# A change to a kernel

A Trainium2 kernel in raw Bass. Each change is traced through the code before it is run; then its result is given, and at the end why.

## The inputs

From the reference program:

~~~python
kernel_name = 'mk_decoder_postln_d2_seqx_r8_72f971'
~~~

The reference program's inputs, by name, type and shape:

~~~text
x: float32 [8, 256, 128]
ctx_1024: float32 [8, 256, 128]
L0_attn_wq: float32 [128, 128]
L0_attn_wk: float32 [128, 128]
L0_attn_wv: float32 [128, 128]
L0_attn_wo: float32 [128, 128]
L0_attn_Aq: float32 [128, 8]
L0_attn_Bq: float32 [8, 128]
L0_attn_Av: float32 [128, 8]
L0_attn_Bv: float32 [8, 128]
L0_xattn_W_Q: float32 [128, 128]
L0_xattn_b_Q: float32 [128]
L0_xattn_W_K: float32 [128, 128]
L0_xattn_b_K: float32 [128]
L0_xattn_W_V: float32 [128, 128]
L0_xattn_b_V: float32 [128]
L0_xattn_W_O: float32 [128, 128]
L0_xattn_b_O: float32 [128]
L0_ffn_weight_q: int8 [128, 128]
L0_ffn_weight_scale: float32 [128]
L0_ffn_bias: float32 [128]
L1_attn_Wq: float32 [128, 128]
L1_attn_Wk: float32 [128, 128]
L1_attn_Wv: float32 [128, 128]
L1_attn_Wb: float32 [128, 4]
L1_attn_conv_q_w: float32 [128, 4]
L1_attn_conv_k_w: float32 [128, 4]
L1_attn_conv_v_w: float32 [128, 4]
L1_attn_fir_short_w: float32 [4, 32, 5]
L1_attn_fir_long_w: float32 [4, 32, 64]
L1_attn_mlp_w1: float32 [144, 128]
L1_attn_mlp_b1: float32 [128]
L1_attn_mlp_w2: float32 [128, 4]
L1_attn_mlp_b2: float32 [4]
L1_attn_log_temp: float32 [4, 1]
L1_attn_o_norm_w: float32 [32]
L1_attn_Wo: float32 [128, 128]
L1_xattn_Wq: float32 [128, 128]
L1_xattn_bq: float32 [128]
L1_xattn_Wk: float32 [128, 128]
L1_xattn_bk: float32 [128]
L1_xattn_Wv: float32 [128, 128]
L1_xattn_bv: float32 [128]
L1_xattn_Wo: float32 [128, 128]
L1_xattn_bo: float32 [128]
L1_ffn_Wg: float32 [128, 16]
L1_ffn_bg: float32 [16]
L1_ffn_bias: float32 [16]
L1_ffn_W1: float32 [16, 128, 256]
L1_ffn_b1: float32 [16, 256]
L1_ffn_W2: float32 [16, 256, 128]
L1_ffn_b2: float32 [16, 128]
~~~

## The kernel

This version passes the check below. Parts that the changes do not touch are left out, as marked.

~~~python
from contextlib import ExitStack
import concourse.bass as bass
import numpy as np
from concourse import mybir
F32 = mybir.dt.float32
BF16 = mybir.dt.bfloat16
I32 = mybir.dt.int32
ACT = mybir.ActivationFunctionType
ALU = mybir.AluOpType
AX = mybir.AxisListType
P = 128
B, S = 8, 256
GB = 2
G = B // GB
T = GB * S
NT = T // P
# ... lines 17 to 63 left out
PER = {}
# ... lines 65 to 81 left out
def decoder(nc, A, out):
    ctx = ExitStack()
    with ctx:
        def sb(name, shape, dt=F32, life=None):
            return (life or ctx).enter_context(nc.sbuf_tensor(name, shape, dt))
        sems = {}
        def sem(name):
            name = STEPS[name][0] if name in STEPS else name
            if name not in sems:
                sems[name] = ctx.enter_context(nc.semaphore("s_" + name.replace(".", "_")))
            return sems[name]
        def at(name, i, n):
            if name not in STEPS:
                return sem(name), i.value(PER[name], n)
            kind, earlier = STEPS[name]
            return sem(name), i.value(PER[kind], n + earlier + BEFORE.get(kind, 0))
        def stage(kind, prefix, counts):
            for signal, n in counts.items():
                shared = f"{kind}.{signal}"
                STEPS[f"{prefix}.{signal}"] = (shared, PER.get(shared, 0))
                STAGE[f"{prefix}.{signal}"] = n
                PER[shared] = PER.get(shared, 0) + n
        bkA = ctx.enter_context(nc.psum_tensor("bkA", [P, 2, 512], F32))
        bkB = ctx.enter_context(nc.psum_tensor("bkB", [P, 2, 2, 512], F32))
        bkC = ctx.enter_context(nc.psum_tensor("bkC", [P, 512], F32))
        bkD = ctx.enter_context(nc.psum_tensor("bkD", [P, 512], F32))
# ... lines 108 to 122 left out
        ident = w("ident")
# ... lines 124 to 146 left out
        lnv = sb("lnv", [P, NT])
        r0 = sb("r0", [P, NT])
# ... lines 149 to 153 left out
        xs = sb("xs", [P, NT])
# ... lines 155 to 286 left out
        def attention_dve(dve, p, i, rope, causal, bias):
            def rc(name):
                return w(name).rearrange("p (o s) -> p o s", o=1).to_broadcast([P, GB, S])
            for n in range(2):
                bank = bkA if n == 0 else bkB[:, 0]
                if rope:
# ... lines 293 to 296 left out
                    nc.vector.tensor_tensor(v3(rt[:, 1, :]), v3(bank[:, 1, :]), rc("rope_s"), ALU.mult).then_inc(sem(f"{p}.rot"), 1)
# ... lines 298 to 300 left out
                else:
                    dve.wait_ge(*at(f"{p}.proj", i, n + 1))
                    b = w(f"{p}_bq" if n == 0 else f"{p}_bk")
                    nc.vector.tensor_scalar(qf[:, n, :], bank[:, 0, :], b, None, ALU.add).then_inc(sem(f"{p}.rot"), 1)
# ... lines 305 to 313 left out
            def max_parts(b):
# ... lines 315 to 320 left out
                nc.vector.tensor_tensor(mr[:, 0], m, mx16[:, :, :, 0:8], ALU.subtract).then_inc(s, 1)
# ... lines 322 to 324 left out
                nc.vector.tensor_tensor(mr[:, 1], mr[:, 0], mx16[:, :, :, 8:16], ALU.subtract).then_inc(s, 1)
# ... lines 326 to 361 left out
        def attention_act(act, p, i, rope, causal):
            s1, s2 = sem(f"{p}.p1"), sem(f"{p}.p2")
            for n in range(2):
                act.wait_ge(*at(f"{p}.rot", i, (3 if rope else 1) * (n + 1)))
                nc.scalar.copy(part[:, n, 0, :], qf[:, n, :]).then_inc(s1, 1)
            act.wait_ge(*at(f"{p}.proj", i, STAGE[f"{p}.proj"]))
            nc.scalar.copy(vaug[:, :, :, 0:DH],
                           bkB[:, 1, 0, :].rearrange("k (t h d) -> k t h d", t=NT, h=H)).then_inc(sem(f"{p}.v"), 1)
            for n in range(2):
                act.wait_ge(*at(f"{p}.res", i, n + 1))
                nc.scalar.copy(part[:, n, 1, :], resid[:, n, :]).then_inc(s2, 1)
            pairs = H // 2
            for b in range(GB):
# ... lines 375 to 377 left out
                nc.scalar.mul(nmT[:, :, :].rearrange("c t q -> c (t q)"), bkA16[:, 0:S], -1.0).then_inc(sem(f"{p}.nmT"), 1)
                for j in range(pairs):
# ... lines 380 to 384 left out
                    nc.scalar.activation(pT[:, n % 2, 0:wd], bkB[:, n % 2, :, :].rearrange("k t c -> k (t c)")[:, 0:wd],
                                         ACT.Exp, scale=SCALE).then_inc(sem(f"{p}.exp"), 1)
            act.wait_ge(*at(f"{p}.oT_ps", i, 1))
            nc.scalar.copy(oT[:, :], bkD[:, :]).then_inc(sem(f"{p}.oT"), 1)
        def attention_pool(pool, p, i, rope, causal):
            for n in range(2):
                pool.wait_ge(*at(f"{p}.p1", i, n + 1))
                nc.gpsimd.tensor_tensor(resid[:, n, :], qf[:, n, :], part[:, n, 0, :], ALU.subtract).then_inc(sem(f"{p}.res"), 1)
            for n in range(2):
                pool.wait_ge(*at(f"{p}.p2", i, n + 1))
                pool.wait_ge(*at(f"{p}.res", i, n + 1))
                nc.gpsimd.tensor_tensor(part[:, n, 2, :], resid[:, n, :], part[:, n, 1, :], ALU.subtract).then_inc(sem(f"{p}.p3"), 1)
# ... lines 397 to 410 left out
        def norm_dve(dve, p, i, y_ready):
# ... lines 412 to 417 left out
            nc.vector.tensor_tensor(bdif[:, :], bst[:, :, 1], bst[:, :, 4], ALU.subtract).then_inc(s, 1)
# ... lines 419 to 424 left out
            dve.wait_ge(*at(f"{p}.r0", i, 1))
            s = sem(f"{p}.newton")
            nc.vector.scalar_tensor_tensor(out=ra[:, :], in0=var[:, :], scalar=LN_EPS, in1=r0[:, :], op0=ALU.add, op1=ALU.mult).then_inc(s, 1)
            dve.wait_ge(*at(f"{p}.newton", i, 1))
            nc.vector.tensor_tensor(rb[:, :], ra[:, :], r0[:, :], ALU.mult).then_inc(s, 1)
            dve.wait_ge(*at(f"{p}.newton", i, 2))
            nc.vector.tensor_scalar(ra[:, :], rb[:, :], -0.5, 1.5, ALU.mult, ALU.add).then_inc(s, 1)
            dve.wait_ge(*at(f"{p}.newton", i, 3))
            nc.vector.tensor_tensor(rstd[:, :], ra[:, :], r0[:, :], ALU.mult).then_inc(s, 1)
            dve.wait_ge(*at(f"{p}.newton", i, 4))
            for t in range(NT):
                nc.vector.tensor_scalar(xg[:, t, :], y[:, t, :], mean[:, t:t + 1], rstd[:, t:t + 1], ALU.subtract, ALU.mult).then_inc(sem(f"{p}.x"), 1)
        def norm_act(act, p, i, dst):
            act.wait_ge(*at(f"{p}.mv", i, 6))
            nc.scalar.activation(lnv[:, :], var[:, :], ACT.Ln, bias=eps_ln[:, :]).then_inc(sem(f"{p}.lnv"), 1)
            act.wait_ge(*at(f"{p}.lnv", i, 1))
            nc.scalar.activation(r0[:, :], lnv[:, :], ACT.Exp, scale=-0.5).then_inc(sem(f"{p}.r0"), 1)
            if dst is not None:
                act.wait_ge(*at(f"{p}.xT_ps", i, 1))
                nc.scalar.copy(dst, bkA[:, 1, :].rearrange("c (b s) -> c b s", b=GB)).then_inc(sem(f"{p}.xT"), 1)
# ... lines 445 to 452 left out
        def ffn_dve(dve, i):
# ... lines 454 to 456 left out
            nc.vector.tensor_scalar(xs[:, :], am[:, :], 1e-6, 1.0 / 127.0, ALU.max, ALU.mult).then_inc(sem("F.xs"), 1)
            dve.wait_ge(*at("F.xs", i, 1))
            nc.vector.reciprocal(rxs[:, :], xs[:, :]).then_inc(sem("F.rxs"), 1)
# ... lines 460 to 465 left out
            nc.vector.tensor_scalar(xq16[:, :, :], xq[:, :, :], MAGIC, None, ALU.subtract).then_inc(sem("F.xq"), 1)
# ... lines 467 to 473 left out
        def ffn_pool(pool, i):
            pool.wait_ge(*at("n1.x", i, NT))
            pool.wait_ge(*at("F.xq", i, 1))
            nc.gpsimd.tensor_tensor(xq[:, :, :], xg[:, :, :],
                                    w("ffn_b").rearrange("p (o c) -> p o c", o=1).to_broadcast([P, NT, P]),
                                    ALU.add).then_inc(sem("F.xb"), 1)
        def ffn_pe(pe, i):
# ... lines 481 to 485 left out
            for t in range(NT):
                mm = nc.tensor.matmul(bkA[:, 0, t * P:(t + 1) * P], xqT[:, t * P:(t + 1) * P], ffn_w16[:, :], start=True, stop=True)
            mm.then_inc(sem("F.acc"), 1)
        def ffn_act(act, i):
            act.wait_ge(*at("F.xqT_ps", i, 1))
            nc.scalar.copy(xqT[:, :], bkD16[:, 0:T]).then_inc(sem("F.xqT"), 1)
        TAPS, SHORT, LONG = 4, 5, 64
        NH, DV, BLK = 4, 32, 32
        LEVELS = 5
        NU = P // BLK
        first = ExitStack()
        xTp = sb("xTp", [P, GB, TAPS - 1 + S], life=first)
        conv_bc = sb("conv_bc", [P, TAPS, 3 * P], life=first)
        Wqkv = sb("Wqkv", [P, 3 * P], life=first)
        DW = sb("DW", [P, DCOLS], life=first)
        qkv = sb("qkv", [P, NT, 3 * P], life=first)
        sq = sb("sq", [P, NT, 2 * NH, DV], life=first)
# ... lines 503 to 531 stand in the diff
            pe.wait_ge(*at("n2.xT", i, 1))
            for t in range(NT):
                c = TAPS - 1 + (t % 2) * P
                mm = nc.tensor.matmul(bkD[:, t * NH:(t + 1) * NH], xTp[:, t // 2, c:c + P], dw("Wb"), start=True, stop=True)
            mm.then_inc(sem("D.z"), 1)
            for t in range(NT):
                for j in range(TAPS):
                    c = j + (t % 2) * P
                    mm = nc.tensor.matmul(bkB[:, t // 2, t % 2, 0:3 * P], xTp[:, t // 2, c:c + P], conv_bc[:, j, :],
                                          start=j == 0, stop=j == TAPS - 1)
            mm.then_inc(sem("D.qkv"), 1)
            pe.wait_ge(*at("D.silu", i, 1))
# ... lines 544 to 629 stand in the diff
                                    (sh_tm[:, :, :], sh_d, at("D.shc", i, 1)),
                                    (d_tm[:, :, :, :].rearrange("p b s c -> p (b s) c"), dl_d, at("D.oc", i, 2))):
                sp.wait_ge(*ready)
                sp.dma_start(dst[:, tiles, :], src).then_inc(sem("free"), 16)
        def delta_act(act, i):
            act.wait_ge(*at("D.z", i, 1))
            nc.scalar.activation(ez[:, :], bkD[:, 0:NT * NH], ACT.Exp, scale=-1.0).then_inc(sem("D.ez"), 1)
            act.wait_ge(*at("D.qkv", i, 1))
            nc.scalar.activation(qkv[:, :, :].rearrange("p (a b) c -> p a b c", a=2), bkB[:, :, :, 0:3 * P], ACT.Silu).then_inc(sem("D.silu"), 1)
# ... lines 639 to 680 stand in the diff
            dve.wait_ge(*at("D.ez", i, 1))
            nc.vector.tensor_scalar(eb[:, :], ez[:, :], 1.0, None, ALU.add).then_inc(sem("D.beta"), 1)
            dve.wait_ge(*at("D.beta", i, 1))
# ... lines 684 to 690 stand in the diff
            nc.vector.tensor_tensor(rsb[:, :], rsa[:, :], rs0[:, :], ALU.mult).then_inc(s, 1)
            dve.wait_ge(*at("D.newton", i, 2))
            nc.vector.tensor_scalar(rsa[:, :], rsb[:, :], -0.5, 1.5, ALU.mult, ALU.add).then_inc(s, 1)
            dve.wait_ge(*at("D.newton", i, 3))
            nc.vector.tensor_tensor(rn[:, :], rsa[:, :], rs0[:, :], ALU.mult).then_inc(s, 1)
            dve.wait_ge(*at("D.newton", i, 4))
# ... lines 697 to 748 stand in the diff
        c_view = A["ctx"].rearrange("(n p) c -> p n c", p=P)
        out_view = out.rearrange("(n p) c -> p n c", p=P)
        @block.sync
        def _(sp):
            for n in range(4):
                sp.dma_start(DW[32 * n:32 * n + 32, :], A["DW"][32 * n:32 * n + 32, :]).then_inc(sem("free"), 16)
            sp.dma_start(lora[:, :], A["lora"]).then_inc(s_lora, 16)
            sp.dma_start(rows[:, :], A["rows"]).then_inc(s_rows, 16)
            sp.dma_start(W[:, :], A["W"]).then_inc(s_w, 16)
            sp.dma_start(conv_bc[:, :, :], A["conv"]).then_inc(sem("load_DW"), 16)
            sp.dma_start(Wqkv[:, :], A["Wqkv"]).then_inc(sem("load_DW"), 16)
            sp.dma_start(ffn_wi[:, :], A["ffn_w"]).then_inc(s_wi, 16)
            i = Turn(sp, "first")
# ... lines 762 to 771 left out
        def _(pool):
            nc.gpsimd.memset(vaug[:, :, :, 0:DH], 0.0).then_inc(s_memset, 1)
            nc.gpsimd.memset(vaug[:, :, :, DH:DH + 1], 1.0).then_inc(s_memset, 1)
            nc.gpsimd.memset(vaug[:, :, :, DH + 1:], 0.0).then_inc(s_memset, 1)
            nc.gpsimd.memset(mx16[:, :, :, :], 0.0).then_inc(s_memset, 1)
            nc.gpsimd.memset(eps_ln[:, :], LN_EPS).then_inc(s_memset, 1)
            nc.gpsimd.memset(xTp[:, :, :], 0.0).then_inc(s_memset, 1)
# ... lines 779 to 784 stand in the diff
                attention_pool(pool, "L0", i, True, True)
                attention_pool(pool, "X0", i, False, False)
                ffn_pool(pool, i)
                delta_pool(pool, k, i)
                i.next()
        @block.vector
        def _(dve):
            dve.wait_ge(s_w, 16)
            nc.vector.tensor_copy(ident16[:, :], ident).then_inc(s_const, 1)
            for n, name in enumerate(("mask_qk", "mask_kq")):
                nc.vector.tensor_copy(mask16[:, n, :, :], w(name).rearrange("p (o c) -> p o c", o=1).to_broadcast([P, 2, P])).then_inc(s_const, 1)
            nc.vector.tensor_copy(sel16[:, :, :], w("sel").rearrange("p (g k) -> p g k", g=HG)).then_inc(s_const, 1)
            dve.wait_ge(s_wi, 16)
            nc.vector.tensor_copy(ffn_w16[:, :], ffn_wi[:, :]).then_inc(s_const, 1)
            dve.wait_ge(s_lora_mm, 1)
            for n, name in enumerate(("L0_q", "L0_qs", "L0_v")):
                nc.vector.scalar_tensor_tensor(out=w(name), in0=bkA[:, 0, n * P:(n + 1) * P], scalar=LORA_SCALE,
                                               in1=w(name), op0=ALU.mult, op1=ALU.add).then_inc(s_lora_w, 1)
# ... lines 803 to 809 stand in the diff
                attention_dve(dve, "L0", i, True, True, False)
                norm_dve(dve, "n0", i, at("L0.y", i, 1))
                attention_dve(dve, "X0", i, False, False, True)
                norm_dve(dve, "n1", i, at("X0.y", i, 1))
                ffn_dve(dve, i)
                norm_dve(dve, "n2", i, at("F.y", i, 1))
                delta_dve(dve, k, i)
# ... lines 817 to 823 stand in the diff
                nc.scalar.copy(xT[:, :], bkA[:, 0, :]).then_inc(sem("xgT"), 1)
                nc.scalar.copy(cT[:, :], bkA[:, 1, :]).then_inc(sem("cgT"), 1)
                attention_act(act, "L0", i, True, True)
                norm_act(act, "n0", i, xT[:, :].rearrange("c (b s) -> c b s", b=GB))
# ... lines 828 to 834 left out
        def _(pe):
            pe.wait_ge(s_lora, 16)
            for n, a in enumerate((0, 0, 1)):
                mm = nc.tensor.matmul(bkA[:, 0, n * P:(n + 1) * P], lora[:, a * P:(a + 1) * P],
                                      lora[:, (2 + n) * P:(3 + n) * P], start=True, stop=True)
# ... lines 840 to 846 stand in the diff
            with pe.Fori(0, G) as k:
                pe.wait_ge(*at("xg", i, 16))
                pe.wait_ge(*at("cg", i, 16))
                for t in range(NT):
                    nc.tensor.transpose(bkA[:, 0, t * P:(t + 1) * P], xg[:, t, :], ident)
                for t in range(NT):
                    mm = nc.tensor.transpose(bkA[:, 1, t * P:(t + 1) * P], cg[:, t, :], ident)
# ... lines 854 to 861 left out
        first.close()
# ... lines 863 to 865 left out
        Tz = sb("Tz", [P, 2, FC, TW], life=filt)
        V2 = sb("V2", [P, G * NT, P], life=filt)
        Vc = sb("Vc", [P, 2, G * NT, FH], life=filt)
        Vp = sb("Vp", [P, 2, G * NT, FH], life=filt)
        LL = sb("LL", [G * NT, P, P], life=filt)
        ll_d = nc.dram_tensor("long_scratch", [B * S, P], F32, kind="Internal").ap().rearrange("(n p) c -> p n c", p=P)
# ... lines 872 to 910 left out
        def _(dve):
# ... lines 912 to 920 left out
            def results(k, u):
                dve.wait_ge(*at("L.fir", i, u + 1))
                nc.vector.tensor_scalar(LL[:, :, bass.ds(k * 2 * FC + u * FH, FH)],
                                        bkB[0:G * NT, u % 2, :, :].rearrange("n a (c j) -> n j (a c)", j=P), 1.0, None, ALU.mult).then_inc(sem("L.ll"), 1)
# ... lines 925 to 990 left out
        heads = lambda a: a.rearrange("p t (h d) -> p (t h) d", d=DV)
# ... lines 992 to 996 left out
        def newton(dve, name, i, var, eps, r0_, a_, b_, out_):
# ... lines 998 to 1006 left out
        def gate_dve(dve, i):
# ... lines 1008 to 1011 left out
            nc.vector.tensor_scalar(gmean[:, :], gs1[:, :], 1.0 / DV, None, ALU.mult).then_inc(sem("G.mean"), 1)
            nc.vector.tensor_reduce(gsa[:, :], x4, AX.X, ALU.add, apply_absolute_value=True).then_inc(sem("G.abs"), 1)
            nc.vector.tensor_scalar(stat(0), tsh(gs1), 1.0 / DV, None, ALU.mult).then_inc(sem("G.st"), 1)
# ... lines 1015 to 1017 left out
            nc.vector.tensor_scalar(stat(2), tsh(gsa), 1.0 / DV, None, ALU.mult).then_inc(sem("G.st"), 1)
            dve.wait_ge(*at("G.xsq", i, 1))
            nc.vector.tensor_reduce(gss[:, :], xc[:, :, :, :].rearrange("p t s (h d) -> p (t s h) d", d=DV), AX.X, ALU.add).then_inc(sem("G.ssq"), 1)
            dve.wait_ge(*at("G.ssq", i, 1))
            dve.wait_ge(*at("G.q", i, 1))
            nc.vector.tensor_scalar(stat(1), tsh(gss), 1.0 / DV, None, ALU.mult).then_inc(sem("G.st"), 1)
# ... lines 1024 to 1026 left out
            dve.wait_ge(*at("G.r0", i, 1))
# ... lines 1028 to 1034 left out
            nc.vector.tensor_tensor(f3(la), bkC[:, 0:NS].rearrange("p (t m) -> p t m", t=NT), hb(mw("b2")), ALU.add).then_inc(s, 1)
# ... lines 1036 to 1040 left out
            nc.vector.tensor_tensor(lc[:, :, :], lb[:, :, :], col(lm[:, :]).to_broadcast([P, NT * NH, 4]), ALU.subtract).then_inc(s, 1)
# ... lines 1042 to 1046 left out
            nc.vector.tensor_tensor(la[:, :, :], le[:, :, :], col(lrec[:, :]).to_broadcast([P, NT * NH, 4]), ALU.mult).then_inc(s, 1)
# ... lines 1048 to 1137 left out
            nc.vector.tensor_tensor(rlg[:, :, :], rt0[:, :, :], rb(mw("bias")), ALU.add).then_inc(s, 1)
# ... lines 1139 to 1179 left out
        def experts_act(act, i):
            act.wait_ge(*at("M.rt", i, 4 + NT))
            nc.scalar.activation(red[:, :], rd[:, :], ACT.Exp).then_inc(sem("M.ed"), 1)
            def relu(e):
                for f in range(HID):
# ... lines 1185 to 1187 left out
                    nc.scalar.activation(hr[:, e % 2, f, :], bkB[:, e % 2, f, :], ACT.Relu,
                                         bias=mw("eb1")[:, 2 * e + f:2 * e + f + 1]).then_inc(sem("M.relu"), 1)
# ... lines 1190 to 1199 left out
        def experts_pe(pe, i):
# ... lines 1201 to 1215 left out
            def down(e):
                pe.wait_ge(*at("M.h", i, e + 1))
                for f in range(HID):
                    c = MAT["W2"][0] + (e * HID + f) * P
                    mm = nc.tensor.matmul(bkC[:, :], MW[:, c:c + P], hT[:, e % 2, f, :], start=False, stop=e == NE - 1 and f == HID - 1,
                                          skip_group_check=True)
# ... lines 1222 to 1365 left out
def _layout2(inputs):
    f = lambda n: np.asarray(inputs[n])
    D = np.zeros((P, DCOLS), np.float32)
# ... lines 1369 to 1379 left out
    short = np.zeros((P, 5, P), np.float32)
    for k in range(5):
        short[np.arange(P), k, np.arange(P)] = f("L1_attn_fir_short_w").reshape(P, 5)[:, k]
    put("short", short.reshape(P, -1))
    conv = np.concatenate([f("L1_attn_conv_q_w"), f("L1_attn_conv_k_w"), f("L1_attn_conv_v_w")]).T
    M = np.zeros((P, MCOLS), np.float32)
# ... lines 1386 to 1422 left out
~~~

## The check

Each version is built for the chip and then run in the instruction-level simulator with its race detector on. The run must end, and the outputs must be finite and agree with the reference within bounds. A version can fail by a data race, a semaphore race, a deadlock, NaN or inf, wrong values, a read of memory that it has not written, or a refusal by the build. The simulator fills memory that was never written with NaN and refuses most reads of bytes that still belong to an earlier tile.

## Change 1, to the kernel above

~~~diff
--- before.py
+++ after.py
@@ -503,29 +503,35 @@
         ez, eb, beta = (sb(n, [P, NT * NH], life=first) for n in ("ez", "eb", "beta"))
         ss, lss, rs0, rsa, rsb, rn = (sb(n, [P, NT * 2 * NH], life=first) for n in ("ss", "lss", "rs0", "rsa", "rsb", "rn"))
         qkn = sb("qkn", [P, NT, 2 * NH, DV], life=first)
-        vb = sb("vb", [P, NT, NH, DV], life=first)
-        kb = sb("kb", [P, NT, NH, DV], life=first)
-        kT = sb("kT", [P, NT, 3 * P], life=first)
+        vkb = sb("vkb", [P, NT, 2, NH, DV], life=first)
+        vb, kb = vkb[:, :, 0], vkb[:, :, 1]
+        kT = sb("kT", [P, NT, 2 * P], life=first)
+        kz = sb("kz", [P, 2, NH, P], life=first)
         MT = sb("MT", [P, NT, NH, 2 * P], life=first)
         Cm = sb("Cm", [P, 2, NT * NH, P], life=first)
         LT = sb("LT", [P, NT * NH, P], life=first)
         TTf = sb("TTf", [P, NT * NH, P], life=first)
         Tc, TcT, Xs = (sb(n, [P, NT * NH, BLK], life=first) for n in ("Tc", "TcT", "Xs"))
-        rr = sb("rr", [P, GB, NH, DV], life=first)
-        uu = sb("uu", [P, GB, NH, DV], life=first)
-        wv = sb("wv", [P, GB, NH, DV], life=first)
+        zb = qkv[:, :, 0:2 * P].rearrange("p t (a h d) -> p t a h d", a=2, h=NH)
+        uz = sq[:, :, :, :].rearrange("p t (a h) d -> p t a h d", a=2)
+        u1 = sb("u1", [P, GB, NH, DV], life=first)
+        wT = sb("wT", [P, GB, P], life=first)
         Sbd = sb("Sbd", [P, GB, P], life=first)
         vTp = sb("vTp", [P, GB, SHORT - 1 + S], life=first)
         d_tm = sb("d_tm", [P, GB, 2, P], life=first)
         sh_tm = sb("sh_tm", [P, NT, P], life=first)
         eps_l2 = sb("eps_l2", [P, 1], life=first)
-        PER.update({"D.z": 1, "D.qkv": 1, "D.ez": 1, "D.silu": 1, "D.beta": 2, "D.sq": 1, "D.ss": 1, "D.lss": 1,
-                    "D.rs0": 1, "D.newton": 4, "D.qkn": 1, "D.vkb": 2, "D.tr": NT, "D.trc": NT,
-                    "D.gram": NT, "D.msk": NT, "D.cm": LEVELS, "D.lt": 1, "D.mmX": LEVELS, "D.tc": LEVELS,
-                    "D.tcT": LEVELS, "D.expA": 2 * LEVELS, "D.expD": 2 * LEVELS, "D.xs": LEVELS - 1,
-                    "D.mmY": LEVELS - 1, "D.ks": 1, "D.r": 1, "D.u": 2 * NU, "D.uc": 2 * NU, "D.lu": 2 * (NU - 1),
-                    "D.w": 2 * (NU - 1), "D.S": 1, "D.Sbd": 1, "D.o": 2, "D.oc": 2, "D.vT": 1, "D.vTc": 1,
-                    "D.sh": 1, "D.shc": 1})
+        PER.update({"D.z": 1, "D.qkv": 1, "D.ez": 1, "D.silu": 1, "D.beta": 2, "D.sq": 1, "D.ss": 1,
+                    "D.qkn": 1, "D.vkb": 2, "D.tr": NT, "D.trc": NT, "D.kz": NT * NH,
+                    "D.gram": NT, "D.msk": NT + 1, "D.cm": LEVELS - 1, "D.lt": 1, "D.mmX": 2 * LEVELS, "D.tc": 2 * LEVELS,
+                    "D.tcT": 2 * LEVELS, "D.expA": 4 * LEVELS + 4, "D.expD": 4 * LEVELS + 4, "D.xs": 2 * (LEVELS - 1),
+                    "D.mmY": 2 * (LEVELS - 1), "D.g": NT, "D.mmZ": 2 * NU, "D.zz": 2 * (NU - 1) + 1, "D.uz": 3,
+                    "D.state": 3, "D.Sbd": 1, "D.o": 2, "D.oc": 2,
+                    "D.vT": 1, "D.vTc": 1, "D.sh": 1, "D.shc": 1})
+        half = lambda a: slice(NT * NH // 2 * a, NT * NH // 2 * (a + 1))
+        X_bank = lambda a: (bkC, bkD)[a][:, 0:NT * NH // 2 * BLK].rearrange("p (m c) -> p m c", c=BLK)
+        Y_bank = lambda a: bkB[:, 0, a, 0:NT * NH // 2 * BLK].rearrange("p (m c) -> p m c", c=BLK)
+        Z_bank = bkA[:, :, :].rearrange("p b (s a h d) -> p (b s) a h d", s=2, a=2, h=NH)
         def dw(name):
             return DW[:, DAT[name][0]:DAT[name][1]]
         def delta_pe(pe, i):
@@ -544,86 +550,94 @@
             for t in range(NT):
                 mm = nc.tensor.transpose(bkC[:, t * P:(t + 1) * P], qkv[:, t, 2 * P:3 * P], ident)
             mm.then_inc(sem("D.vT"), 1)
+            pe.wait_ge(*at("D.vTc", i, 1))
+            for t in range(NT):
+                for j in range(SHORT):
+                    c = j + (t % 2) * P
+                    mm = nc.tensor.matmul(bkD[:, t * P:(t + 1) * P], vTp[:, t // 2, c:c + P], dw("short")[:, j * P:(j + 1) * P],
+                                          start=j == 0, stop=j == SHORT - 1)
+            mm.then_inc(sem("D.sh"), 1)
             pe.wait_ge(*at("D.qkn", i, 1))
             pe.wait_ge(*at("D.vkb", i, 2))
             for t in range(NT):
                 if t >= 2:
                     pe.wait_ge(*at("D.trc", i, t - 1))
+                    pe.wait_ge(*at("D.kz", i, NH * (t - 1)))
                 for n, a in enumerate((qkn[:, t, NH:2 * NH, :], kb[:, t, :, :], qkn[:, t, 0:NH, :])):
                     mm = nc.tensor.transpose(bkA[:, t % 2, n * P:(n + 1) * P], a.rearrange("q h d -> q (h d)"), ident)
                 mm.then_inc(sem("D.tr"), 1)
             for t in range(NT):
                 pe.wait_ge(*at("D.trc", i, t + 1))
-                if t:
-                    pe.wait_ge(*at("D.msk", i, t))
+                pe.wait_ge(*at("D.kz", i, NH * (t + 1)))
+                if t >= 2:
+                    pe.wait_ge(*at("D.msk", i, t - 1))
                 for h in range(NH):
-                    r = slice(DV * h, DV * (h + 1))
-                    mm = nc.tensor.matmul(bkB[:, h // 2, h % 2, 0:2 * P], kT[r, t, 0:P], kT[r, t, P:3 * P], start=True, stop=True)
+                    mm = nc.tensor.matmul(bkB[:, t % 2, h // 2, h % 2 * 2 * P:(h % 2 + 1) * 2 * P], kz[:, t % 2, h, :], kT[:, t, :],
+                                          start=True, stop=True)
                 mm.then_inc(sem("D.gram"), 1)
-            pe.wait_ge(*at("D.vTc", i, 1))
-            for t in range(NT):
-                for j in range(SHORT):
-                    c = j + (t % 2) * P
-                    mm = nc.tensor.matmul(bkA[:, 1, t * P:(t + 1) * P], vTp[:, t // 2, c:c + P], dw("short")[:, j * P:(j + 1) * P],
-                                          start=j == 0, stop=j == SHORT - 1)
-            mm.then_inc(sem("D.sh"), 1)
             for l in range(LEVELS):
-                pe.wait_ge(*at("D.cm", i, l + 1))
-                if l:
-                    pe.wait_ge(*at("D.tc", i, l))
-                for m in range(NT * NH):
-                    rhs = dw("ident32") if l == 0 else Tc[:, m, :]
-                    mm = nc.tensor.matmul(bkC[:, m * BLK:(m + 1) * BLK], Cm[:, l % 2, m, :], rhs, start=True, stop=True)
-                mm.then_inc(sem("D.mmX"), 1)
-                if l:
-                    pe.wait_ge(*at("D.xs", i, l))
-                    pe.wait_ge(*at("D.expA", i, 2 * l))
-                    pe.wait_ge(*at("D.expD", i, 2 * l))
-                    for m in range(NT * NH):
-                        mm = nc.tensor.matmul(bkD[:, m * BLK:(m + 1) * BLK], TTf[:, m, :], Xs[:, m, :], start=True, stop=True)
+                for a in range(2):
+                    if a == 0:
+                        pe.wait_ge(*(at("D.cm", i, l) if l else at("D.msk", i, NT + 1)))
+                    if l:
+                        pe.wait_ge(*at("D.tc", i, 2 * (l - 1) + a + 1))
+                    for m in range(8):
+                        rhs = Tc[:, 8 * a + m, :] if l else dw("ident32")
+                        mm = nc.tensor.matmul(X_bank(a)[:, m, :], Cm[:, l % 2, 8 * a + m, :], rhs, start=True, stop=True)
+                    mm.then_inc(sem("D.mmX"), 1)
+                for a in range(2 if l else 0):
+                    pe.wait_ge(*at("D.xs", i, 2 * (l - 1) + a + 1))
+                    pe.wait_ge(*at("D.expA", i, 4 * (l - 1) + 2 * a + 2))
+                    pe.wait_ge(*at("D.expD", i, 4 * (l - 1) + 2 * a + 2))
+                    for m in range(8):
+                        mm = nc.tensor.matmul(Y_bank(a)[:, m, :], TTf[:, 8 * a + m, :], Xs[:, 8 * a + m, :], start=True, stop=True)
                     mm.then_inc(sem("D.mmY"), 1)
-            pe.wait_ge(*at("D.expA", i, 2 * LEVELS))
-            pe.wait_ge(*at("D.expD", i, 2 * LEVELS))
+            pe.wait_ge(*at("D.expA", i, 4 * LEVELS + 2))
+            pe.wait_ge(*at("D.expD", i, 4 * LEVELS + 2))
             pe.wait_ge(*at("D.lt", i, 1))
-            for s in range(2):
-                if s:
-                    pe.wait_ge(*at("D.Sbd", i, 1))
-                    for b in range(GB):
-                        mm = nc.tensor.matmul(bkD[:, b * P:(b + 1) * P], kT[:, 2 * b + 1, P:2 * P], Sbd[:, b, :], start=True, stop=True)
-                    mm.then_inc(sem("D.ks"), 1)
-                    pe.wait_ge(*at("D.r", i, 1))
-                for n in range(NU):
-                    if n:
-                        pe.wait_ge(*at("D.uc", i, NU * s + n))
-                        for b in range(GB):
-                            for h in range(NH):
-                                mm = nc.tensor.matmul(bkD[:, b * P + h * DV:b * P + (h + 1) * DV], LT[:, (2 * b + s) * NH + h, :],
-                                                      uu[:, b, h, :], start=True, stop=True)
-                        mm.then_inc(sem("D.lu"), 1)
-                        pe.wait_ge(*at("D.w", i, (NU - 1) * s + n))
-                    for b in range(GB):
+            for t in range(NT):
+                for h in range(NH):
+                    mm = nc.tensor.matmul(bkB[:, t // 2, t % 2, h * P:(h + 1) * P], Cm[:, 1, t * NH + h, :], LT[:, t * NH + h, :],
+                                          start=True, stop=True)
+                mm.then_inc(sem("D.g"), 1)
+            for n in range(NU):
+                for b in range(GB):
+                    if n == 0:
+                        pe.wait_ge(*at("D.expA" if b else "D.expD", i, 4 * LEVELS + 4))
+                    else:
+                        pe.wait_ge(*at("D.zz", i, 2 * (n - 1) + b + 1))
+                    for t in (2 * b, 2 * b + 1):
                         for h in range(NH):
-                            rhs = wv[:, b, h, :] if n else rr[:, b, h, :] if s else vb[:, 2 * b, h, :]
-                            mm = nc.tensor.matmul(bkC[:, b * P + h * DV:b * P + (h + 1) * DV], TTf[:, (2 * b + s) * NH + h, :],
-                                                  rhs, start=True, stop=True)
-                    mm.then_inc(sem("D.u"), 1)
-                pe.wait_ge(*at("D.uc", i, NU * (s + 1)))
-                if s == 0:
-                    for b in range(GB):
-                        mm = nc.tensor.matmul(bkD[:, b * P:(b + 1) * P], qkn[:, 2 * b, NH:2 * NH, :].rearrange("q h d -> q (h d)"),
-                                              uu[:, b, :, :].rearrange("q h d -> q (h d)"), start=True, stop=True)
-                    mm.then_inc(sem("D.S"), 1)
-                else:
-                    pe.wait_ge(*at("D.oc", i, 1))
-                for b in range(GB):
-                    t = 2 * b + s
-                    if s:
-                        nc.tensor.matmul(bkA[:, 0, b * P:(b + 1) * P], kT[:, t, 2 * P:3 * P], Sbd[:, b, :],
-                                         start=True, stop=False, skip_group_check=True)
-                    for h in range(NH):
-                        mm = nc.tensor.matmul(bkA[:, 0, b * P + h * DV:b * P + (h + 1) * DV], MT[:, t, h, P:2 * P], uu[:, b, h, :],
-                                              start=s == 0, stop=True, skip_group_check=True)
-                mm.then_inc(sem("D.o"), 1)
+                            m = t * NH + h
+                            mm = nc.tensor.matmul(Z_bank[:, t, :, h, :], (LT if n + 1 < NU else TTf)[:, m, :],
+                                                  (zb if n else vkb)[:, t, :, h, :], start=True, stop=True)
+                    mm.then_inc(sem("D.mmZ"), 1)
+            pe.wait_ge(*at("D.uz", i, 2))
+            for b in range(GB):
+                mm = nc.tensor.matmul(bkD[:, b * P:(b + 1) * P], qkn[:, 2 * b, NH:2 * NH, :].rearrange("q h d -> q (h d)"),
+                                      uz[:, 2 * b, 0, :, :].rearrange("q h d -> q (h d)"), start=True, stop=True)
+            mm.then_inc(sem("D.state"), 1)
+            for b in range(GB):
+                mm = nc.tensor.transpose(bkC[:, b * P:(b + 1) * P], uz[:, 2 * b + 1, 1, :, :].rearrange("q h d -> q (h d)"), ident)
+            mm.then_inc(sem("D.state"), 1)
+            for b in range(GB):
+                for h in range(NH):
+                    mm = nc.tensor.matmul(bkB[:, 0, 0, b * P + h * DV:b * P + (h + 1) * DV], MT[:, 2 * b, h, P:2 * P], uz[:, 2 * b, 0, h, :],
+                                          start=True, stop=True, skip_group_check=True)
+            mm.then_inc(sem("D.o"), 1)
+            pe.wait_ge(*at("D.Sbd", i, 1))
+            pe.wait_ge(*at("D.uz", i, 3))
+            for b in range(GB):
+                mm = nc.tensor.matmul(bkD[:, b * P:(b + 1) * P], wT[:, b, :], Sbd[:, b, :], start=True, stop=True)
+            mm.then_inc(sem("D.state"), 1)
+            pe.wait_ge(*at("D.zz", i, 2 * (NU - 1) + 1))
+            for b in range(GB):
+                nc.tensor.matmul(bkB[:, 0, 1, b * P:(b + 1) * P], kT[:, 2 * b + 1, P:2 * P], Sbd[:, b, :],
+                                 start=True, stop=False, skip_group_check=True)
+                for h in range(NH):
+                    mm = nc.tensor.matmul(bkB[:, 0, 1, b * P + h * DV:b * P + (h + 1) * DV], MT[:, 2 * b + 1, h, P:2 * P], u1[:, b, h, :],
+                                          start=False, stop=True, skip_group_check=True)
+            mm.then_inc(sem("D.o"), 1)
         def delta_sp(sp, k, i):
             tiles = bass.ds(k * NT, NT)
             for src, dst, ready in ((qkv[:, :, 2 * P:3 * P], v_d, at("D.silu", i, 1)), (xg[:, :, :], x3_d, at("n2.x", i, NT)),
@@ -639,42 +653,49 @@
             act.wait_ge(*at("D.vT", i, 1))
             nc.scalar.copy(vTp[:, :, SHORT - 1:], bkC[:, :].rearrange("c (b s) -> c b s", b=GB)).then_inc(sem("D.vTc"), 1)
             act.wait_ge(*at("D.ss", i, 1))
-            nc.scalar.activation(lss[:, :], ss[:, :], ACT.Ln, bias=eps_l2[:, :]).then_inc(sem("D.lss"), 1)
-            act.wait_ge(*at("D.lss", i, 1))
-            nc.scalar.activation(rs0[:, :], lss[:, :], ACT.Exp, scale=-0.5).then_inc(sem("D.rs0"), 1)
+            nc.scalar.activation(lss[:, :], ss[:, :], ACT.Ln, bias=eps_l2[:, :]).then_inc(sem("D.lnv"), 1)
+            act.wait_ge(*at("D.lnv", i, 1))
+            nc.scalar.activation(rs0[:, :], lss[:, :], ACT.Exp, scale=-0.5).then_inc(sem("D.r0"), 1)
             for t in range(NT):
                 act.wait_ge(*at("D.tr", i, t + 1))
-                nc.scalar.copy(kT[:, t, :], bkA[:, t % 2, 0:3 * P]).then_inc(sem("D.trc"), 1)
+                nc.scalar.copy(kT[:, t, :], bkA[:, t % 2, P:3 * P]).then_inc(sem("D.trc"), 1)
             for l in range(LEVELS):
-                if l:
-                    act.wait_ge(*at("D.mmX", i, l + 1))
-                    nc.scalar.copy(Xs[:, :, :], bkC[:, :].rearrange("p (m c) -> p m c", c=BLK)).then_inc(sem("D.xs"), 1)
-                act.wait_ge(*at("D.tcT", i, l + 1))
-                for k in (0, 1):
-                    r = slice(BLK * k, BLK * (k + 1))
-                    nc.scalar.copy(TTf[r, :, r], TcT[r, :, :]).then_inc(sem("D.expA"), 1)
-            for n in range(2 * NU):
-                act.wait_ge(*at("D.u", i, n + 1))
-                if n == NU:
-                    act.wait_ge(*at("D.o", i, 1))
-                nc.scalar.copy(uu[:, :, :, :], bkC[:, 0:GB * P].rearrange("p (b h d) -> p b h d", b=GB, h=NH)).then_inc(sem("D.uc"), 1)
+                for a in range(2 if l else 0):
+                    act.wait_ge(*at("D.mmX", i, 2 * l + a + 1))
+                    nc.scalar.copy(Xs[:, half(a), :], X_bank(a)).then_inc(sem("D.xs"), 1)
+                for a in range(2):
+                    act.wait_ge(*at("D.tcT", i, 2 * l + a + 1))
+                    for k in (0, 1):
+                        r = slice(BLK * k, BLK * (k + 1))
+                        nc.scalar.copy(TTf[r, half(a), r], TcT[r, half(a), :]).then_inc(sem("D.expA"), 1)
+            for k in (0, 1):
+                r = slice(BLK * k, BLK * (k + 1))
+                nc.scalar.copy(Cm[r, 1, :, r], Tc[r, :, :]).then_inc(sem("D.expA"), 1)
+            for t in (2, 3):
+                act.wait_ge(*at("D.g", i, t + 1))
+                nc.scalar.copy(LT[:, t * NH:(t + 1) * NH, :], bkB[:, t // 2, t % 2, :].rearrange("p (h c) -> p h c", h=NH)).then_inc(sem("D.expA"), 1)
+            for b in range(GB):
+                act.wait_ge(*at("D.mmZ", i, 2 * (NU - 1) + b + 1))
+                nc.scalar.copy(uz[:, 2 * b:2 * b + 2, :, :, :], Z_bank[:, 2 * b:2 * b + 2]).then_inc(sem("D.uz"), 1)
+            act.wait_ge(*at("D.state", i, 2))
+            nc.scalar.copy(wT[:, :, :], bkC[:, 0:GB * P].rearrange("p (b c) -> p b c", b=GB)).then_inc(sem("D.uz"), 1)
         def delta_pool(pool, k, i):
             pool.wait_ge(*at("D.silu", i, 1))
             qk = qkv[:, :, 0:2 * P].rearrange("p t (h d) -> p t h d", d=DV)
             nc.gpsimd.tensor_tensor(sq[:, :, :, :], qk, qk, ALU.mult).then_inc(sem("D.sq"), 1)
             bb = beta[:, :].rearrange("p (t h o) -> p t h o", h=NH, o=1).to_broadcast([P, NT, NH, DV])
             pool.wait_ge(*at("D.beta", i, 2))
-            nc.gpsimd.tensor_tensor(vb[:, :, :, :], qkv[:, :, 2 * P:3 * P].rearrange("p t (h d) -> p t h d", d=DV), bb, ALU.mult).then_inc(sem("D.vkb"), 1)
+            nc.gpsimd.tensor_tensor(vb, qkv[:, :, 2 * P:3 * P].rearrange("p t (h d) -> p t h d", d=DV), bb, ALU.mult).then_inc(sem("D.vkb"), 1)
             pool.wait_ge(*at("D.qkn", i, 1))
-            nc.gpsimd.tensor_tensor(kb[:, :, :, :], qkn[:, :, NH:2 * NH, :], bb, ALU.mult).then_inc(sem("D.vkb"), 1)
+            nc.gpsimd.tensor_tensor(kb, qkn[:, :, NH:2 * NH, :], bb, ALU.mult).then_inc(sem("D.vkb"), 1)
             A = MT[:, :, :, 0:P].rearrange("p t h c -> p (t h) c")
             def masked(out, name, done):
                 nc.gpsimd.tensor_tensor(out, A, dw(name).rearrange("p (o c) -> p o c", o=1).to_broadcast([P, NT * NH, P]),
                                         ALU.mult).then_inc(done, 1)
             pool.wait_ge(*at("D.msk", i, NT))
-            for l in range(LEVELS):
+            for l in range(1, LEVELS):
                 if l >= 2:
-                    pool.wait_ge(*at("D.mmX", i, l - 1))
+                    pool.wait_ge(*at("D.mmX", i, 2 * (l - 1)))
                 masked(Cm[:, l % 2, :, :], f"level{l}", sem("D.cm"))
             masked(LT[:, :, :], "off", sem("D.lt"))
         def delta_dve(dve, k, i):
@@ -684,7 +705,7 @@
             nc.vector.reciprocal(beta[:, :], eb[:, :]).then_inc(sem("D.beta"), 1)
             dve.wait_ge(*at("D.sq", i, 1))
             nc.vector.tensor_reduce(ss[:, :].rearrange("p (t h) -> p t h", t=NT), sq[:, :, :, :], AX.X, ALU.add).then_inc(sem("D.ss"), 1)
-            dve.wait_ge(*at("D.rs0", i, 1))
+            dve.wait_ge(*at("D.r0", i, 1))
             s = sem("D.newton")
             nc.vector.scalar_tensor_tensor(out=rsa[:, :], in0=ss[:, :], scalar=1e-6, in1=rs0[:, :], op0=ALU.add, op1=ALU.mult).then_inc(s, 1)
             dve.wait_ge(*at("D.newton", i, 1))
@@ -697,52 +718,72 @@
             nc.vector.tensor_tensor(qkn[:, :, :, :], qkv[:, :, 0:2 * P].rearrange("p t (h d) -> p t h d", d=DV),
                                     rn[:, :].rearrange("p (t h o) -> p t h o", t=NT, o=1).to_broadcast([P, NT, 2 * NH, DV]),
                                     ALU.mult).then_inc(sem("D.qkn"), 1)
-            for t in range(NT):
-                dve.wait_ge(*at("D.gram", i, t + 1))
-                nc.vector.tensor_tensor(MT[:, t, :, :], bkB[:, :, :, 0:2 * P].rearrange("p a b c -> p (a b) c"),
-                                        dw("mask2").rearrange("p (o c) -> p o c", o=1).to_broadcast([P, NH, 2 * P]),
-                                        ALU.mult).then_inc(sem("D.msk"), 1)
             dve.wait_ge(*at("D.sh", i, 1))
-            nc.vector.tensor_copy(sh_tm[:, :, :], bkA[:, 1, :].rearrange("p (t c) -> p t c", t=NT)).then_inc(sem("D.shc"), 1)
+            nc.vector.tensor_copy(sh_tm[:, :, :], bkD[:, :].rearrange("p (t c) -> p t c", t=NT)).then_inc(sem("D.shc"), 1)
+            for t in range(NT + 2):
+                if t < NT:
+                    dve.wait_ge(*at("D.tr", i, t + 1))
+                    if t >= 2:
+                        dve.wait_ge(*at("D.gram", i, t - 1))
+                    for h in range(NH):
+                        r = slice(DV * h, DV * (h + 1))
+                        nc.vector.tensor_copy(kz[r, t % 2, h, :], bkA[r, t % 2, 0:P]).then_inc(sem("D.kz"), 1)
+                if t >= 2:
+                    dve.wait_ge(*at("D.gram", i, t - 1))
+                    nc.vector.tensor_tensor(MT[:, t - 2, :, :], bkB[:, t % 2, :, :].rearrange("p a (b c) -> p (a b) c", b=2),
+                                            dw("mask2").rearrange("p (o c) -> p o c", o=1).to_broadcast([P, NH, 2 * P]),
+                                            ALU.mult).then_inc(sem("D.msk"), 1)
+            dve.wait_ge(*at("D.msk", i, NT))
+            nc.vector.tensor_tensor(Cm[:, 0, :, :], MT[:, :, :, 0:P].rearrange("p t h c -> p (t h) c"),
+                                    dw("level0").rearrange("p (o c) -> p o c", o=1).to_broadcast([P, NT * NH, P]),
+                                    ALU.mult).then_inc(sem("D.msk"), 1)
             for l in range(LEVELS):
-                if l == 0:
-                    dve.wait_ge(*at("D.mmX", i, 1))
-                    prev, new = dw("ident32").rearrange("p (o c) -> p o c", o=1).to_broadcast([P, NT * NH, BLK]), bkC
-                else:
-                    dve.wait_ge(*at("D.mmY", i, l))
-                    prev, new = Tc[:, :, :], bkD
-                nc.vector.tensor_tensor(Tc[:, :, :], prev, new[:, :].rearrange("p (m c) -> p m c", c=BLK), ALU.subtract).then_inc(sem("D.tc"), 1)
-                dve.wait_ge(*at("D.tc", i, l + 1))
-                if l:
-                    dve.wait_ge(*at("D.expA", i, 2 * l))
-                nc.vector.transpose(TcT[:, :, :].rearrange("p m c -> p (m c)"), Tc[:, :, :].rearrange("p m c -> p (m c)")).then_inc(sem("D.tcT"), 1)
-                dve.wait_ge(*at("D.tcT", i, l + 1))
-                for n in (2, 3):
-                    r = slice(BLK * n, BLK * (n + 1))
-                    nc.vector.tensor_copy(TTf[r, :, r], TcT[r, :, :]).then_inc(sem("D.expD"), 1)
-            ps = lambda bank: bank[:, 0:GB * P].rearrange("p (b h d) -> p b h d", b=GB, h=NH)
-            rows4 = lambda a, s: a.rearrange("p (b s) h d -> p s b h d", s=2)[:, s]
-            for s in range(2):
-                if s:
-                    dve.wait_ge(*at("D.ks", i, 1))
-                    nc.vector.tensor_tensor(rr[:, :, :, :], rows4(vb[:, :, :, :], 1), ps(bkD), ALU.subtract).then_inc(sem("D.r"), 1)
-                for n in range(1, NU):
-                    dve.wait_ge(*at("D.lu", i, (NU - 1) * s + n))
-                    if s:
-                        dve.wait_ge(*at("D.r", i, 1))
-                    nc.vector.tensor_tensor(wv[:, :, :, :], rr[:, :, :, :] if s else rows4(vb[:, :, :, :], 0), ps(bkD), ALU.subtract).then_inc(sem("D.w"), 1)
-                if s == 0:
-                    dve.wait_ge(*at("D.S", i, 1))
-                    nc.vector.tensor_tensor(Sbd[:, :, :], bkD[:, 0:GB * P].rearrange("p (b c) -> p b c", b=GB),
-                                            dw("heads").rearrange("p (o c) -> p o c", o=1).to_broadcast([P, GB, P]),
-                                            ALU.mult).then_inc(sem("D.Sbd"), 1)
-                dve.wait_ge(*at("D.o", i, s + 1))
-                nc.vector.tensor_copy(d_tm[:, :, s, :], bkA[:, 0, 0:GB * P].rearrange("p (b c) -> p b c", b=GB)).then_inc(sem("D.oc"), 1)
+                for a in range(2):
+                    if l == 0:
+                        dve.wait_ge(*at("D.mmX", i, a + 1))
+                        prev, new = dw("ident32").rearrange("p (o c) -> p o c", o=1).to_broadcast([P, NT * NH // 2, BLK]), X_bank(a)
+                    else:
+                        dve.wait_ge(*at("D.mmY", i, 2 * (l - 1) + a + 1))
+                        prev, new = Tc[:, half(a), :], Y_bank(a)
+                    nc.vector.tensor_tensor(Tc[:, half(a), :], prev, new, ALU.subtract).then_inc(sem("D.tc"), 1)
+                    dve.wait_ge(*at("D.tc", i, 2 * l + a + 1))
+                    if l:
+                        dve.wait_ge(*at("D.expA", i, 4 * (l - 1) + 2 * a + 2))
+                    nc.vector.transpose(TcT[:, half(a), :].rearrange("p m c -> p (m c)"),
+                                        Tc[:, half(a), :].rearrange("p m c -> p (m c)")).then_inc(sem("D.tcT"), 1)
+                    dve.wait_ge(*at("D.tcT", i, 2 * l + a + 1))
+                    for n in (2, 3):
+                        r = slice(BLK * n, BLK * (n + 1))
+                        nc.vector.tensor_copy(TTf[r, half(a), r], TcT[r, half(a), :]).then_inc(sem("D.expD"), 1)
+            for n in (2, 3):
+                r = slice(BLK * n, BLK * (n + 1))
+                nc.vector.tensor_copy(Cm[r, 1, :, r], Tc[r, :, :]).then_inc(sem("D.expD"), 1)
+            for t in (0, 1):
+                dve.wait_ge(*at("D.g", i, t + 1))
+                nc.vector.tensor_copy(LT[:, t * NH:(t + 1) * NH, :], bkB[:, t // 2, t % 2, :].rearrange("p (h c) -> p h c", h=NH)).then_inc(sem("D.expD"), 1)
+            for n in range(NU - 1):
+                for b in range(GB):
+                    dve.wait_ge(*at("D.mmZ", i, 2 * n + b + 1))
+                    nc.vector.tensor_tensor(qkv[:, 2 * b:2 * b + 2, 0:2 * P],
+                                            vkb[:, 2 * b:2 * b + 2, :, :, :].rearrange("p t a h d -> p t (a h d)"),
+                                            bkA[:, b, :].rearrange("p (t c) -> p t c", t=2), ALU.subtract).then_inc(sem("D.zz"), 1)
+            dve.wait_ge(*at("D.state", i, 1))
+            nc.vector.tensor_tensor(Sbd[:, :, :], bkD[:, 0:GB * P].rearrange("p (b c) -> p b c", b=GB),
+                                    dw("heads").rearrange("p (o c) -> p o c", o=1).to_broadcast([P, GB, P]),
+                                    ALU.mult).then_inc(sem("D.Sbd"), 1)
+            dve.wait_ge(*at("D.o", i, 1))
+            nc.vector.tensor_copy(d_tm[:, :, 0, :], bkB[:, 0, 0, 0:GB * P].rearrange("p (b c) -> p b c", b=GB)).then_inc(sem("D.oc"), 1)
+            dve.wait_ge(*at("D.state", i, 3))
+            nc.vector.tensor_tensor(u1[:, :, :, :], uz[:, :, 0, :, :].rearrange("p (b s) h d -> p s b h d", s=2)[:, 1],
+                                    bkD[:, 0:GB * P].rearrange("p (b h d) -> p b h d", b=GB, h=NH), ALU.subtract).then_inc(sem("D.zz"), 1)
+            dve.wait_ge(*at("D.o", i, 2))
+            nc.vector.tensor_copy(d_tm[:, :, 1, :], bkB[:, 0, 1, 0:GB * P].rearrange("p (b c) -> p b c", b=GB)).then_inc(sem("D.oc"), 1)
         attention_counts("L0", True)
         attention_counts("X0", False)
         for n, transposed in (("n0", True), ("n1", False), ("n2", True)):
             norm_counts(n, transposed)
-        s_w, s_rows, s_lora, s_x, s_c, s_wi = (sem(n) for n in ("load_w", "load_rows", "load_lora", "load_x", "load_c", "load_wi"))
+        stage("N", "D", {"lnv": 1, "r0": 1, "newton": 4})
+        s_w, s_rows, s_lora, s_wi = (sem(n) for n in ("load_w", "load_rows", "load_lora", "load_wi"))
         s_const, s_lora_mm, s_lora_w, s_memset = (sem(n) for n in ("const", "lora_mm", "lora_w", "memset"))
         block = first.enter_context(nc.Block())
         x_view = A["x"].rearrange("(n p) c -> p n c", p=P)
@@ -779,6 +820,7 @@
             nc.gpsimd.memset(vTp[:, :, :], 0.0).then_inc(s_memset, 1)
             nc.gpsimd.memset(TTf[:, :, :], 0.0).then_inc(s_memset, 1)
             nc.gpsimd.memset(eps_l2[:, :], 1e-6).then_inc(s_memset, 1)
+            nc.gpsimd.memset(kz[:, :, :, :], 0.0).then_inc(s_memset, 1)
             pool.wait_ge(sem("free"), 64)
             i = Turn(pool, "first")
             with pool.Fori(0, G) as k:
@@ -803,7 +845,7 @@
             dve.wait_ge(sem("load_DW"), 32)
             for j in range(TAPS):
                 nc.vector.tensor_tensor(conv_bc[:, j, :], conv_bc[:, j, :], Wqkv[:, :], ALU.mult).then_inc(s_const, 1)
-            dve.wait_ge(s_memset, 9)
+            dve.wait_ge(s_memset, 10)
             dve.wait_ge(sem("free"), 64)
             i = Turn(dve, "first")
             with dve.Fori(0, G) as k:
@@ -817,7 +859,7 @@
                 i.next()
         @block.scalar
         def _(act):
-            act.wait_ge(s_memset, 9)
+            act.wait_ge(s_memset, 10)
             i = Turn(act, "first")
             with act.Fori(0, G) as k:
                 act.wait_ge(*at("xgT_ps", i, 1))
@@ -840,7 +882,7 @@
             mm.then_inc(s_lora_mm, 1)
             pe.wait_ge(s_lora_w, 3)
             pe.wait_ge(s_rows, 16)
-            pe.wait_ge(s_memset, 9)
+            pe.wait_ge(s_memset, 10)
             pe.wait_ge(sem("free"), 64)
             pe.wait_ge(s_const, 5 + TAPS)
             i = Turn(pe, "first")
~~~

### Trace

1. The hunks, in order.
   - Buffers: `vkb` replaces `vb`/`kb`, `kT` shrinks, `kz`, `u1`, `wT` are new, and `rr`/`uu`/`wv` go. `zb` aliases `qkv[0:2P]` and `uz` aliases `sq`.
   - `PER` is renewed, with bank helpers `X_bank` (bkC, bkD), `Y_bank` (bkB[0,a]) and `Z_bank` (bkA).
   - `delta_pe`: the short filter moves to bkD; gram uses `kz`; levels split in halves; then `D.g`, `D.mmZ`, `D.state`, `D.o`.
   - `delta_act` and `delta_pool` follow suit; pool starts its masks at level 1.
   - `delta_dve`: `kz` copies, level 0 mask, halves, `zz`, `u1`.
   - `stage("N","D",...)`; `s_x`, `s_c` dropped; a tenth memset, with waits raised from 9 to 10.

2. Space. `vkb` is 4096 B, as `vb`+`kb` were. `kT` goes from 6144 to 4096, `kz` adds 4096, three 1024 B buffers go and two come. Net +1024 B per partition. The total cannot be formed; growth is small.

3. Do the counts match `PER`?
   - ACT `expA`: 5 levels × 2 halves × 2 = 20, plus 2 for Cm and 2 for LT = 24 = 4·5+4. DVE `expD`: the same 24.
   - `kz` 4×4=16, `msk` 4+1, `cm` 4 (levels 1 to 4), `mmX`, `tc`, `tcT` 10, `xs`, `mmY` 8.
   - `mmZ` 8, `zz` 6+1, `uz` 2+1, `state` 3, `o` and `oc` 2. All agree.
   - Memsets: six printed before, then vTp, TTf, eps_l2, kz: 10, matching all three waits.

4. Shared names. `D.lnv`, `D.r0`, `D.newton` now map to stage kind `N`, registered after n0, n1, n2, the order of execution. ACT alone increments the first two and DVE the third, in program order, so no foreign increment can satisfy a wait. `norm_counts` is left out.

5. Is bkD free for the early filter? ACT reads bkD in `ez`; PE writes it after `D.vTc`. ACT issues ez, silu, vTc in that order, and the Trainium skill's PSUM page states ScalarE's queue is strict FIFO, so vTc finished implies ez finished. DVE's `shc` read of bkD precedes `msk` 5, which PE awaits before `mmX` writes bkD. Ordered.

6. Can the tr/kz/gram loops block? tr t=2 needs `trc` 1 and `kz` 4; t=3 needs `trc` 2 and `kz` 8. DVE supplies 8 before its own t=2 wait on `gram` 1. Gram t=0 needs `trc` 1 and `kz` 4, so gram 1 appears. DVE t=2 gives kz 12 and msk 1, which gram t=2 needs. DVE t=3 needs gram 2, already reachable; t=4 and t=5 only mask grams 3 and 4. No cycle. Slot t%2 of `kz` is rewritten only after gram t-1, counting the gram of t-2. The rows of `kz` outside head h stay zero from the memset, so the full 128-row contraction is right.

7. Do ACT and DVE meet in one bank? `nc.scalar.copy(kT[:, t, :], bkA[:, t % 2, P:3 * P])` and `nc.vector.tensor_copy(kz[r, t % 2, h, :], bkA[r, t % 2, 0:P])` both wait only on `D.tr` t+1. ACT reads columns 128 to 383 and DVE columns 0 to 127 of the same bank, and nothing orders them. The Trainium skill's PSUM page says that two engines reading one bank and quadrant at once collide on the chip. This is a real hazard of the hardware. Neither access writes, however, the columns are disjoint, and a data race as such needs a write. PE rewrites that bank only after both `trc` and `kz`. This place stays open as far as the simulator counts read against read.

8. Levels. `mmX` l=1 a=1 waits `tc` 2, which read X_bank(1) at level 0; from l=2 the bank's ACT reader `xs` was already awaited by `mmY`. `mmY` l=1 a=0 waits `xs` 1, `expA` 2, `expD` 2; l=4 a=1 waits `xs` 8 and exp 16. DVE's TcT rewrite waits `expA` 4(l-1)+2a+2, the same half of the prior level. Cm slots: DVE fills slot 0 for level 0; pool level 2 waits `mmX` 2, level 3 waits 4, level 4 waits 6. Each slot's last reader has ended.

9. Values of the new solve. Cm slot 1 holds level 3, assumed confined to 32-blocks like the diagonal blocks `Tc` later overwrites. The mask contents are left out. `D.g` then gives Tᵀ·LT, the transpose of Loff·T. n=0 gives Loff·T·vkb and `zz` forms vkb minus it; n=1 and n=2 repeat with `zb`, giving three corrections, sufficient for four nilpotent blocks. n=3 uses `TTf`, giving T·zb. Chunk 1 subtracts w·S into `u1`, and `kT[:, 2b+1, P:2P]` is now q, as the copy skips the first 128 columns. The algebra holds.

10. LT rewriting: t=0,1 by DVE from bkB[0,*], t=2,3 by ACT from bkB[1,*], after `D.g` t+1, so the banks differ. `mmZ` n=0 waits expD 24 for b=0 and expA 24 for b=1, matching those writers. Bank b of bkA is rewritten after `zz` 2(n-1)+b+1; `zb` is rewritten after `mmZ` 2n+b+1. Ordered.

11. Aliases. `zz` writes qkv columns 0 to 255; the DMA to `v_d` reads 256 to 383. Their other readers, sq and qkn, ended long before. `uz` covers `sq`, whose reader `ss` also ended.

12. Tail. PE issues state 1, state 2 and `o` 1 before waiting `Sbd`, so DVE's `o` 1 wait cannot block. bkD is rewritten after `Sbd`. bkB[0,1] takes start=True, then start=False heads per b; the second b's start clears bits after the first b's sums are complete. bkC's last ACT reader `xs` was awaited. SP awaits `oc` 2 before the next turn; the line issuing the next `xg` load is left out.

13. Operands. Every subtract takes one PSUM input; pool touches only SBUF; quadrant slices start at 0, 32, 64, 96. Z outputs are [P,2,32] within one bank.

14. Weighing. No count, wait or value disagrees. The riskiest access is the pair of reads in step 7; neither writes and their bank's next writer waits for both, so a pass is forecast, with the data race as the alternative if reads alone count as a bank conflict.

Verdict before the run: it passes the check (chance of passing: 62 in 100).

### Result

The version failed with a data race.

~~~text
PsumBankConflict: PSUM bank conflict (core 0): Activation READ(bkA) and the earlier DVE READ(bkA) both use PSUM bank 0, partitions 0-31, and nothing orders them: the earlier instruction is DVE instruction #216 and engine Activation is only synchronized with DVE instructions through #214.
Prior Instruction I-887 : DVE TensorCopy wait:S[s_D_tr]>=R[DVE_wait_first_0] out=[dt.float32@kz_set:[[1024, 32], [1, 128]]] in=[dt.float32@bkA_set:[[1024, 32], [1, 128]]]  update:S[s_D_kz]++1
Current Instruction I-1376 : ACT TensorCopy wait:S[s_D_tr]>=R[Activation_wait_first_2] out=[dt.float32@kT_set:[[1024, 128], [1, 256]]] in=[dt.float32@bkA_set+128:[[1024, 128], [1, 256]]]  update:S[s_D_trc]++1
~~~

## Trying a fix

Step 7: the message pairs DVE's `kz` copy, first head (partitions 0-31), with ACT's `kT` copy in bank 0 of `bkA`. Both wait only on `D.tr`. ACT must also await that tile's four `D.kz` increments, the last covering the fourth quadrant.

~~~diff
--- before.py
+++ after.py
@@ -659,4 +659,5 @@
             for t in range(NT):
                 act.wait_ge(*at("D.tr", i, t + 1))
+                act.wait_ge(*at("D.kz", i, NH * (t + 1)))
                 nc.scalar.copy(kT[:, t, :], bkA[:, t % 2, P:3 * P]).then_inc(sem("D.trc"), 1)
             for l in range(LEVELS):
~~~

Each ACT read now follows all four DVE reads of its tile, and PE already awaits `D.trc` before reusing the bank. No cycle arises: `kz` of tile t needs the gram of tile t-2, hence only that earlier tile's `D.trc`. The count is 4(t+1), at most 16 as in `PER`, and DVE alone increments it. Space is unchanged. The remaining risk is a later fault in the solve, including the left-out mask values, which the first one hid. Chance of passing: 82 in 100.

The patched version passed the check.

The run confirms that waiting for `at("D.kz", i, NH * (t + 1))` orders the two reads; the patched version was not run on a chip. It cures the fault and keeps the rest of change 1. It gives up the overlap of the `kT` and `kz` copies of one tile, and for tiles 2 and 3 the `kT` copy now also follows the gram of tile t-2, for which the `kz` copies wait. The fix's words "hence only that earlier tile's `D.trc`" are false: PE issues all four tiles' transposes before the first gram, and those of tile 3 wait for `D.trc` 2 and `D.kz` 8, so the gram of tile 0 also needs the `kT` and `kz` copies of tile 1. There is still no cycle, because the copies of tiles 0 and 1 wait for no gram. "Both wait only on `D.tr`" holds for tiles 0 and 1; for tiles 2 and 3 DVE also waits for `D.gram` of tile t-2, which does not order its reads against ACT's read of tile t. The cause's "ACT must also await" is too strong: DVE waiting for `at("D.trc", i, t + 1)` before its copies would order them as well.

## Why change 1 failed

The rule that decides the case is the one on the Trainium skill's PSUM page: two engines may not use one bank and quadrant at once, reads against reads and disjoint columns included. Before the change ACT alone copied all three blocks, with `bkA[:, t % 2, 0:3 * P]`, so there was no second reader to order.

A chip is exposed too: the same page says that such overlapping ScalarE and VectorE reads raise `PSUM_COLLISION` and mostly return wrong data.

The trace in hindsight. Step 7 found the exact pair and cited the right rule, then left it open because "a data race as such needs a write". The check reports reads by two engines that share a bank and quadrant as a conflict when nothing orders them, and step 14 forecast a pass on the strength of "neither writes". The rule already cited in step 7 should have decided the forecast.

Step 14's point that the "bank's next writer waits for both" protects against PE writing early, not against two readers meeting. The counts in step 3 hold, and the pass of the patched version, which adds one wait and changes no count, agrees with them.

To carry over. When a change splits the evacuation of one PSUM bank between ScalarE and VectorE, check that a wait orders the two reads wherever they share a quadrant; disjoint columns and the absence of a write do not excuse them.
